# A change to a kernel

A Trainium2 kernel in raw Bass. Each change is traced through the code before it is run; then its result is given, and at the end why.

## The inputs

From the reference program:

~~~python
kernel_name = 'mk_gnn_resnorm_d4_gnn_r8_f2c5f4'
~~~

The reference program's inputs, by name, type and shape:

~~~text
x: float32 [12500, 64]
src: int32 [200000]
dst: int32 [200000]
edge_attr_64: float32 [200000, 64]
edge_type_8: int32 [200000]
edge_weight: float32 [200000]
L0_gnn_W_self: float32 [64, 64]
L0_gnn_W_neigh: float32 [64, 64]
L0_gnn_bias: float32 [64]
L1_gnn_W1: float32 [64, 64]
L1_gnn_b1: float32 [64]
L1_gnn_W2: float32 [64, 64]
L1_gnn_b2: float32 [64]
L2_gnn_W: float32 [64, 128]
L2_gnn_b: float32 [64]
L2_gnn_gamma: float32 [64]
L2_gnn_beta: float32 [64]
L3_gnn_W_self: float32 [64, 64]
L3_gnn_b_self: float32 [64]
L3_gnn_W: float32 [8, 64, 64]
L3_gnn_att_src: float32 [8, 64]
L3_gnn_att_dst: float32 [8, 64]
L3_gnn_bias: float32 [8, 64]
~~~

## The kernel

This version passes the check below. Parts that the changes do not touch are left out, as marked.

~~~python
import concourse.bass as bass
from concourse import mybir
from contextlib import ExitStack
N, E, D, R = 12500, 200000, 64, 8
P, S = 128, 8
GE = P * S
G = -(-E // GE)
EP = G * GE
Q = 4
IT = G // Q
W = 128
NW = -(-N // W)
NP = NW * W
FW = 32
BT = 7
NB = NW // BT
BC = BT * W
HB = BC // 2
TAIL = N - (NB - 1) * BC
TAIL_TILES, TAIL_ROWS = TAIL // W, TAIL % W
HROW = 72
T = EP // P
SG = G // 2
# ... lines 24 to 26 left out
H = 64
# ... lines 28 to 42 left out
def program(nc, x, src_p, dst_p, type_p, weight_p, dst_f, type_f, dst_c, dst_w, type_w, edge_attr, weights, out):
    f32, i32, i16, bf16 = mybir.dt.float32, mybir.dt.int32, mybir.dt.int16, mybir.dt.bfloat16
    ALU, ACT, AX = mybir.AluOpType, mybir.ActivationFunctionType, mybir.AxisListType
    dram = lambda n, s, d=f32: nc.dram_tensor(n, s, d, kind="Internal").ap()
    x1_d, x2_d, x3_d = dram("x1_d", (NP, D)), dram("x2_d", (NP, D)), dram("x3_d", (NP, D))
    rel_d = dram("rel_d", (NP * R, HROW))
# ... lines 49 to 52 left out
    with ExitStack() as ctx:
        sb = lambda n, s, d=f32: ctx.enter_context(nc.sbuf_tensor(n, s, d))
        ps = lambda n, s: ctx.enter_context(nc.psum_tensor(n, s, f32))
        sem = lambda n: ctx.enter_context(nc.semaphore(n))
        ident, iota = sb("ident", [128, 128]), sb("iota", [128, W])
        fine_col, node_col = sb("fine_col", [128, NP // FW]), sb("node_col", [128, NW])
        half_col = sb("half_col", [128, 2 * NW])
        rel_col = sb("rel_col", [128, R])
        wt = {n: sb("w_" + n, [128 if n == "wcat" else s[0], s[1]]) for n, s in WEIGHTS}
# ... lines 62 to 68 stand in the diff
        gat = sb("gat", [P, Q, S, HROW])
        ea = sb("ea", [P, Q, S, D])
        msg = sb("msg", [P, 2, S, HROW])
        oh = sb("oh", [P, 2, S, W])
        dstf, edge_w, typef = [sb(n, [P, G + 1, S]) for n in ("dstf", "edge_w", "typef")]
        trip, trip_s = sb("trip", [128, T * 3]), sb("trip_s", [128, T * 3])
# ... lines 75 to 78 left out
        sum_t = sb("sum_t", [128, NP + W - FW])
        deg = sb("deg", [128, NW])
        dtab = sb("dtab", [128, NW, 2 * R])
# ... lines 82 to 87 left out
        xs, xt = sb("xs", [128, 2, BT, D]), sb("xt", [128, 2, BC])
        work = sb("work", [128, 4 * LB])
        def part_of(buf, at, *shape):
            size = 1
            for n in shape:
                size *= n
            flat, names = buf[:, at:at + size], "abc"[:len(shape)]
            return flat.rearrange(f"p ({' '.join(names)}) -> p {' '.join(names)}", **dict(zip(names, shape)))
        xd = part_of(work, 0, 2, BT, D + 1)
        ya, yb = part_of(work, 910, BT, D), part_of(work, 1358, BT, D)
# ... lines 98 to 104 stand in the diff
        pair_of = lambda buf, k, s: buf[:, k, s:s + 2, :].rearrange("p s d -> p (s d)")
        trip_flat, scan_flat = trip[0:P, :], trip_s[0:P, :]
        dtab3 = trip_s[:, :].bitcast(bf16).rearrange("p (w v c k r) -> p w v c k r", w=NW, v=2, c=2, k=3)
# ... lines 108 to 110 left out
        dst16 = scan_flat[:, 2 * T:2 * T + T // 2].bitcast(i16)
        stat_i = oh[0:SG, :, :, :].rearrange("p a s w -> p (a s w)")[:, 0:2 * GE].bitcast(i32)
# ... lines 113 to 119 stand in the diff
        edge_s, self_s, best = [work[0:CR, k * LB:(k + 1) * LB] for k in range(1, 4)]
        hre = ea[:, :, :, :].rearrange("p q s d -> p (q s d)")[:, 0:2 * S * HROW]
# ... lines 122 to 138 left out
        p_all = ps("p_all", [128, 4, 512])
        p_sum, p_tr = p_all[:, 0:2, :], p_all[:, 2:4, :]
        p_a, p_b = ps("p_a", [128, 2, 512]), ps("p_b", [128, 2, 512])
# ... lines 142 to 151 stand in the diff
        s_wload, s_const, s_vconst = sem("s_wload"), sem("s_const"), sem("s_vconst")
        s_cols, s_rows, s_win = sem("s_cols"), sem("s_rows"), sem("s_win")
        s_prep, s_patch, s_sdw = sem("s_prep"), sem("s_patch"), sem("s_sdw")
        s_key, s_keyst, s_zero = sem("s_key"), sem("s_keyst"), sem("s_zero")
# ... lines 156 to 176 left out
        NS = 6
        s_tail = sem("s_tail")
        s_xs = [sem(f"s_xs{u}") for u in range(2)]
        s_xfree = [sem(f"s_xfree{n}") for n in range(NS)]
        s_tr = {n: sem(f"s_tr{n}") for n in (0, 1, 2, 4, 5)}
        s_stage = {n: sem(f"s_stage{n}") for n in (0, 1, 2, 4, 5)}
        s_mid = {n: sem(f"s_mid{n}") for n in (1, 2, 3, 5)}
        s_act = {n: sem(f"s_act{n}") for n in (1, 2, 3, 4)}
        s_mm = [sem(f"s_mm{n}") for n in range(NS)]
        s_sqrt_in, s_sqrt = sem("s_sqrt_in"), sem("s_sqrt")
# ... lines 187 to 192 stand in the diff
        s_h, s_hc = [[sem(f"{n}{k}") for k in range(4)] for n in ("s_h", "s_hc")]
        s_sd, s_block, s_redo, s_go = sem("s_sd"), sem("s_block"), sem("s_redo"), sem("s_go")
        s_more = sem("s_more")
        s_vch, s_pch = sem("s_vch"), sem("s_pch")
        s_turn = sem("s_turn")
        every_pass = [*s_idx, *s_gat, *s_free, *s_ea, *s_hest, *s_held, s_pre, s_msg, *s_oh[0], *s_oh[1], *s_oh[2],
# ... lines 199 to 205 stand in the diff
            def __init__(self, eng, s):
                self.eng, self.s, self.n = eng, s, 0
            def start(self):
                self.eng.sem_clear(self.s)
                self.n = 0
            def add(self, ins):
                ins.then_inc(self.s, 1)
                self.n += 1
            def wait(self):
                self.eng.wait_ge(self.s, self.n)
            def __call__(self, ins):
                self.add(ins)
                self.wait()
        def wait_reg(eng, s, v):
            eng.wait_ge(s, v)
            eng.sem_inc(s_turn, 1)
        def wait_for(eng, s, v):
            if isinstance(v, int):
                eng.wait_ge(s, v)
            else:
                wait_reg(eng, s, v)
# ... lines 227 to 235 left out
        def behind_the_pass(eng, step, more=0):
# ... lines 237 to 263 left out
        def two_step(eng, first, second):
            def snap(v):
                return v if isinstance(v, int) else eng.snap(v)
            first(0, 0, 0)
            with eng.Fori(0, NI - 1) as it:
                first(it, 1, snap(it * 2 + 1))
                second(it, 0, snap(it * 2))
                first(snap(it + 1), 0, snap(it * 2 + 2))
                second(it, 1, snap(it * 2 + 1))
            first(NI - 1, 1, NB - 1)
            for u in range(2):
                second(NI - 1, u, NB - 2 + u)
        def half(t):
            return slice(D * (t % 2), D * (t % 2) + D)
        def turned_tile(u, t):
            return xt[half(t), u, (t // 2) * W:(t // 2 + 1) * W]
        def h_slot(n, t, b):
            k = t // 2 % 2 * 2 + t % 2
            per = 1 if k == 3 else 2
            return k, b * per + (t // 4 + 1 + (NB * per if n == 5 else 0))
        def rows(table, b):
            return table[bass.ds(b * BC, BC), :].rearrange("(t p) d -> p t d", p=W)
# ... lines 286 to 289 left out
        def by_tile(ap, width):
            return bc(ap.unsqueeze(2), P, S, width)
        def nodes(b, width=BC, at=0):
            return bass.ds(b * BC + at, width)
# ... lines 294 to 300 stand in the diff
            sp.dma_start(stat_i, dst_f.rearrange("(a g e) -> g a e", a=2, g=SG)).then_inc(s_load[0], 16)
# ... lines 302 to 308 left out
            for name, _ in WEIGHTS:
                sp.dma_start(wt[name][0:weights[name].shape[0], :], weights[name]).then_inc(s_wload, 16)
            sp.dma_start(wt["wcat"][D:2 * D, :], weights["wcat"]).then_inc(s_wload, 16)
            for k in range(2):
                sp.dma_start(wself2[half(k), :], weights["wself"]).then_inc(s_wload, 16)
                sp.dma_start(wj2[half(k), :], weights["wj"]).then_inc(s_wload, 16)
                sp.dma_start(w12[half(k), :], weights["w1"]).then_inc(s_wload, 16)
            sp.wait_ge(s_prep, 1)
            sp.dma_start(wn66[0:D, 0:D], weights["wn"]).then_inc(s_patch, 16)
            sp.dma_start(ident_b[HROW:HROW + 1, :], brow[0:1, :]).then_inc(s_patch, 16)
# ... lines 319 to 325 stand in the diff
                wait_reg(sp, s_free[q], it + (2 + IT * n))
# ... lines 327 to 332 left out
            def dense_io(n):
                r0 = (NB - 1) * BC
                def load(u, b):
                    sp.dma_start(xs[:, u, :, :], rows(X[n], b)).then_inc(s_xs[u], 16)
                def load_last():
                    load(1, NB - 1)
# ... lines 339 to 348 stand in the diff
                    sp.dma_start(out[r0:r0 + TAIL_TILES * W, :].rearrange("(t p) d -> p t d", p=W),
                                 yo[:, 1, 0:TAIL_TILES, :]).then_inc(s_yst[1], 16)
                    sp.dma_start(out[r0 + TAIL_TILES * W:N, :], yo[0:TAIL_ROWS, 1, TAIL_TILES, :])\
                        .then_inc(s_tail, 16)
                def give(u, it, b, last=False):
                    if n == 2:
# ... lines 355 to 369 stand in the diff
                    load(u, u)
                sp.wait_ge(used, 1 + credit)
                load(0, 2)
                if n == 5:
                    sp.wait_ge(used, 2 + credit)
                    load(1, 3)
                    with sp.Fori(0, NI - 2) as it:
                        for u in range(2):
                            b = it * 2 + u
                            wait_reg(sp, used, b + (3 + credit))
                            load(u, b + 4)
                            give(u, it, b)
                else:
                    with sp.Fori(0, NI - 2) as it:
                        for u in range(2):
                            b = it * 2 + u
                            wait_reg(sp, used, b + (2 + credit))
                            load(1 - u, b + 3)
                            give(u, it, b)
                    sp.wait_ge(used, NB - 2 + credit)
                    load_last()
                for b in range(NB - 4, NB):
                    give(b % 2, b // 2, b, b == NB - 1)
                if n == 2:
                    return
# ... lines 395 to 400 stand in the diff
                    if Q <= c < 2 * BODY:
# ... lines 402 to 421 left out
                if n:
                    sp.wait_ge(s_xfree[n - 1], NB + 2)
                behind_the_pass(sp, io, Q)
                if n < 2:
                    sp.sem_inc(s_table, 1)
# ... lines 427 to 432 left out
            sp.wait_ge(s_keyst, 32)
# ... lines 434 to 441 stand in the diff
            def near(k):
# ... lines 443 to 447 left out
            sp.wait_ge(s_zero, 3)
# ... lines 449 to 472 left out
            with sp.If(out_of_order(sp)):
# ... lines 474 to 492 left out
                dense_io(1)
                first_indices(2, src_p)
# ... lines 495 to 502 stand in the diff
                    dst_row(u, u)
                with sp.Fori(0, IT - 1) as it:
# ... lines 505 to 546 left out
        def _(pool):
# ... lines 548 to 584 left out
            with pool.Fori(0, NI) as it:
                for u in range(2):
                    for piece, (lo, hi) in enumerate(((0, 4), (4, BT))):
                        k, count = h_slot(5, hi - 1, it * 2 + u)
                        wait_reg(pool, s_hc[k], count + 1)
                        width = R * D // 2
# ... lines 591 to 597 left out
        def _(act):
            def square_root(n, b, k, per):
                wait_reg(act, s_sqrt_in, b * per + (roots_upto[n] + k + 1))
                if k == per - 1:
                    nc.scalar.activation(r2[:, :], r2[:, :], ACT.Sqrt, bias=eps_col[:, 0:1], scale=1.0 / D)\
                        .then_inc(s_sqrt, 1)
                else:
                    nc.scalar.activation(r1[:, :], r1[:, :], ACT.Sqrt).then_inc(s_sqrt, 1)
            act.wait_ge(s_vconst, 1)
            nc.scalar.activation(sum_t[0:D + 2, :], bc(blank[0:D + 2, :], D + 2, NP + W - FW), ACT.Copy).then_inc(s_again_exp, 1)
            def stage_in(n, width):
                def copies(it, u, b):
                    wait_reg(act, s_mm[n], b + 1)
# ... lines 611 to 613 left out
                    wait_reg(act, s_tr[n], b + 1)
                    nc.scalar.activation(xt[0:D, u, :], p_tr_flat[0:D, 0:BC], ACT.Copy).then_inc(s_stage[n], 1)
# ... lines 616 to 622 stand in the diff
            def roots(n, per):
                at = list(roots_upto).index(n)
                nc.scalar.activation(root_table[:, at:at + 1], eps_col[:, 0:1], ACT.Sqrt)
                def take(it, u, b):
                    for k in range(per):
                        square_root(n, b, k, per)
                return take
            def shared(n):
                at = list(roots_upto).index(n)
                nc.scalar.activation(root_table[:, at:at + 1], eps_col[:, 0:1], ACT.Sqrt)
# ... lines 633 to 666 left out
            def turn2(u, b):
                wait_for(act, s_mm[2], b + 1)
                wait_for(act, s_tr[2], b + 3)
                nc.scalar.activation(stage[0:D + 1, u, :], p_tr_flat[0:D + 1, 0:BC], ACT.Copy)\
                    .then_inc(s_stage[2], 1)
# ... lines 672 to 677 left out
            def layers34():
# ... lines 679 to 703 stand in the diff
                act.dma_start(above, dtab[0:64, 1:NW, :]).then_inc(s_shifted, 16)
                act.wait_ge(s_zero, 3)
# ... lines 706 to 813 left out
        def _(pe):
            pe.wait_ge(s_const, 2)
            pe.wait_ge(s_cols, 1)
            for c in range(6):
                for a in range(2):
                    at, bank = (c % 2) * G + a * SG, p_b[0:1, 0, :] if c > 3 else p_a[0:1, c // 2, :]
# ... lines 820 to 844 left out
            def transposes(n, width, src):
                for t in range(BT):
                    ins = nc.tensor.transpose(p_tr[0:width, t // 4, (t % 4) * W:(t % 4 + 1) * W], src(t), ident[:, :])
                ins.then_inc(s_tr[n], 1)
            def tile(buf, u, t, k):
# ... lines 850 to 862 stand in the diff
                        width = pair.shape[1]
                        ins = nc.tensor.transpose(turn_bank[n][u][0:width, t // 2 * W:(t // 2 + 1) * W], pair, ident[:, :])
                    ins.then_inc(s_tr[n], 1)
                return take
# ... lines 867 to 877 stand in the diff
                wait_reg(pe, s_xfree[0], b + 1)
                for t in range(BT):
                    nc.tensor.matmul(p_a[:, u, t * D:(t + 1) * D], tile(xt, u, t, D + 1), wt["ws65"][:, :],
# ... lines 881 to 883 left out
                ins.then_inc(s_mm[0], 1)
            def layer1(it, u, b):
                wait_reg(pe, s_xs[u], it * 16 + 16 * (1 + NI * 1))
                wait_reg(pe, s_stage[1], b + 1)
                transposes(1, D, lambda t: xs[:, u, t, :])
                wait_reg(pe, s_stage[1], b + 2)
# ... lines 890 to 969 left out
            def pass2(it, c):
                j, b, u = block_of(it, c)
                if j == 3:
                    wait_for(pe, s_stage[2], b + 2)
                    wait_for(pe, s_mid[2], b + 2)
                    wait_for(pe, s_block, b + (1 + NB))
# ... lines 976 to 980 left out
                    ins.then_inc(s_mm[2], 1)
                if live(c):
                    add_up_pairs(2, it, c, lambda s: pair_of(got, c % Q, s))
                if j == 1:
                    wait_for(pe, s_act[2], b + 1)
                    wait_for(pe, s_stage[2], b + 1)
# ... lines 987 to 1011 stand in the diff
                    wait_reg(pe, s_oh[3][0], cum + k + 1)
                    w = within(first + k * 2, 2 * NW - 1)
                    table = dtab3.rearrange("p w v c k r -> p (w v) (c k r)")[:, bass.ds(w, 1), :]
                    table = table.rearrange("p a e -> p (a e)")
# ... lines 1016 to 1026 left out
            def turned(to, some_wide, at, some):
                row = some_wide[:, at:at + CH, :].rearrange("p g r -> p (g r)")
                return nc.tensor.matmul(to, row, some, start=True, stop=True)
            def lay_scores(k):
# ... lines 1031 to 1033 left out
                width = H // S
# ... lines 1035 to 1070 left out
            with pe.If(out_of_order(pe)):
# ... lines 1072 to 1088 left out
                with pe.Fori(0, NI) as it:
                    for u in range(2):
                        b = pe.snap(it * 2 + u)
                        wait_reg(pe, s_act[2], b + 1)
                        wait_reg(pe, s_stage[2], b + 1)
                        transposes(2, D + 1, lambda t: xd[:, u, t, :])
                        wait_reg(pe, s_stage[2], b + 2)
                        wait_reg(pe, s_mid[2], b + 1)
                        for h, bank in ((0, p_a), (1, p_b)):
                            nc.tensor.matmul(bank[0:D, u, 0:HB], wd65[:, :], stage[0:D + 1, u, h * HB:(h + 1) * HB],
                                             start=True, stop=False)
# ... lines 1100 to 1107 stand in the diff
                    for h in range(2):
                        wait_reg(pe, s_any_acc, g * 2 + (h + 1))
                        nc.tensor.matmul(p_a[0:1, 0, 0:HE], ones_col[:, :], any_alpha, start=True, stop=True)\
                            .then_inc(s_any_sum, 1)
                sum_pass(5, HROW, lambda it, q: wait_reg(pe, s_msg, it * Q + (2 * G + q + 1)),
                         lambda q, s: msg[:, q % 2, s, :])
            def products5(it, u, b):
                wait_reg(pe, s_stage[5], b + 2)
                wait_reg(pe, s_xfree[5], b + 2)
# ... lines 1117 to 1139 left out
        def _(dve):
            ch = Chain(dve, s_vch)
            vec = nc.vector
            def first_credits():
                for q in range(Q):
                    dve.sem_inc(s_free[q], 1)
# ... lines 1146 to 1152 stand in the diff
            first_credits()
            vec.memset(eps_col[:, :], EPS_LN)
# ... lines 1155 to 1180 left out
            for table in range(3):
                first, more, before, upto_g = (wrows[:, 2 * table, :], wrows[:, 2 * table + 1, :],
# ... lines 1183 to 1202 left out
            ch(vec.tensor_reduce(out=brow[0:1, 0:D], in_=wt["rbias"][0:1, :].rearrange("a (r d) -> a d r", r=R),
                                 op=ALU.add, axis=AX.X))
# ... lines 1205 to 1211 stand in the diff
                vec.memset(typef[:, G, :], 0.0)
                ch.add(vec.tensor_copy(typef[:, 0:G, :].rearrange("p g s -> p (g s)"), type_i))
# ... lines 1214 to 1281 left out
            def layer_norm(n, b, u):
                ch(vec.tensor_reduce(out=r2[:, :], in_=ya[:, :, :], op=ALU.add, axis=AX.X))
                ch(vec.scalar_tensor_tensor(out=ya[:, :, :], in0=bc(r2[:, :].unsqueeze(2), 128, BT, D), scalar=-1.0 / D,
                                            in1=ya[:, :, :], op0=ALU.mult, op1=ALU.add))
# ... lines 1286 to 1297 stand in the diff
            yn = p_a[:, 1, 0:BT * D].rearrange("p (t d) -> p t d", t=BT)
            at_group = {}
# ... lines 1300 to 1304 left out
            def square_sum(r):
# ... lines 1306 to 1308 left out
                dve.sem_inc(s_sqrt_in, 1)
# ... lines 1310 to 1402 left out
            def pass1(it, c):
# ... lines 1404 to 1415 left out
                if j == 2:
                    wait_for(dve, s_tr[1], b + 1)
                    vec.tensor_copy(stage[0:D, u, :], p_tr_flat[0:D, 0:BC]).then_inc(s_stage[1], 1)
                if j == 6:
                    wait_for(dve, s_mm[1], b + 3)
                    loaded(1, it, c, u)
                    ch(vec.tensor_tensor(yn, bank(p_a, 0, D), xs[:, u, :, :], ALU.add))
                    dve.sem_inc(s_xfree[1], 1)
                    centre_and_square()
                if j == 7:
# ... lines 1426 to 1431 stand in the diff
                if live(c):
                    one_hots(2, it, c)
                if j == 3:
                    wait_for(dve, s_mm[2], b + 3)
                if j == 5:
                    wait_for(dve, s_mid[2], b + 3)
                if 1 <= c <= 2 * BODY:
                    ins = add_up_pairs(2, it, c)
                    if j == 2:
                        ins.then_inc(s_block, 1)
                        wait_for(dve, s_block, b + (1 + NB))
                        ch.wait()
# ... lines 1444 to 1448 left out
                if j == 0:
                    loaded(2, it, c, u)
                    wait_for(dve, s_tr[2], b + 1)
                    dv = deg[:, bass.ds(b * BT, BT)]
                    vec.tensor_copy(xd[:, u, :, D], dv)
                    vec.tensor_tensor(xd[:, u, :, 0:D], xs[:, u, :, :], bc(dv.unsqueeze(2), 128, BT, D), ALU.mult)\
                        .then_inc(s_act[2], 1)
                if j == 1:
                    wait_for(dve, s_act[2], b + 1)
                    dve.sem_inc(s_xfree[2], 1)
# ... lines 1459 to 1464 stand in the diff
            def finish(n, p):
                def residual(it, u, b):
                    ch.start()
                    wait_reg(dve, s_mm[n], b + 3)
                    wait_reg(dve, s_xs[u], it * 16 + 16 * (1 + NI * n))
                    ch(vec.tensor_tensor(ya[:, :, :], bank(p, u, D), xs[:, u, :, :], ALU.add))
                    dve.sem_inc(s_xfree[n], 1)
# ... lines 1472 to 1482 stand in the diff
                ch(vec.reciprocal(bnm[:, 3:4], bnm[:, 2:3]))
                ch(vec.tensor_tensor(bnm[:, 3:4], bnm[:, 3:4], wt["gamma"][:, :], ALU.mult))
# ... lines 1485 to 1523 stand in the diff
                for v in range(2):
                    table = dtab_v[v].rearrange("p w (c r) -> p w c r", c=2)
                    if v == 0:
                        dve.wait_ge(s_shifted, 32)
                    for part in range(3):
# ... lines 1529 to 1534 stand in the diff
            dve.wait_ge(s_table, 4)
# ... lines 1536 to 1808 left out
            vec.memset(stage[D:HROW + 1, :, :], 1.0).then_inc(s_sum[5], 1)
            def scale_self(it, u, b, behind=None, settled=None):
                ch.start()
# ... lines 1812 to 1818 stand in the diff
                dve.sem_inc(s_xfree[5], 1)
                for t in range(BT):
                    k, count = h_slot(5, t, b)
                    wait_reg(dve, s_h[k], count)
                    vec.tensor_tensor(self_h[u][:, t, :, :], h_bank[5][k].rearrange("p (r d) -> p r d", r=R),
                                      bc(self_w[:, t, :].unsqueeze(2), 128, R, D), ALU.mult)\
                        .then_inc(s_hc[k], 1)
# ... lines 1826 to 1829 left out
                wait_reg(dve, s_hc[k], count + 1)
# ... lines 1831 to 1904 left out
~~~

## The check

Each version is built for the chip and then run in the instruction-level simulator with its race detector on. The run must end, and the outputs must be finite and agree with the reference within bounds. A version can fail by a data race, a semaphore race, a deadlock, NaN or inf, wrong values, a read of memory that it has not written, or a refusal by the build. The simulator fills memory that was never written with NaN and refuses most reads of bytes that still belong to an earlier tile.

## Change 1, to the kernel above

~~~diff
--- before.py
+++ after.py
@@ -62,7 +62,7 @@
         wn66, wj66 = sb("wn66", [D + 2, D + 2]), sb("wj66", [D + 2, D])
         wj2, w12 = sb("wj2", [2 * D, D]), sb("w12", [2 * D, D])
         wd65, wself2 = sb("wd65", [65, D]), sb("wself2", [2 * D, D])
-        sdw, brow = sb("sdw", [2 * D, 2 * R]), sb("brow", [1, HROW])
+        sdw, brow = sb("sdw", [2 * D, 4 * R]), sb("brow", [1, HROW])
         ident_b = sb("ident_b", [HROW + 1, HROW])
         eps_col, root_table = sb("eps_col", [128, 1]), sb("root_table", [128, NS_ROOTS])
         idx = sb("idx", [P, Q, S], i32)
@@ -98,7 +98,7 @@
         yo, stage = part_of(work, 1806, 2, BT, D), part_of(work, 2702, 2, BC)
         r1, r2 = sb("r1", [128, BT]), sb("r2", [128, BT])
         sd, self_w = sb("sd", [128, BT, 2 * R]), sb("self_w", [128, BT, R])
-        bn, bnm = sb("bn", [D, 25, 6]), sb("bnm", [D, 6])
+        bn, bnm = sb("bn", [D, 2 * NB, 6]), sb("bnm", [D, 6])
         tight = lambda buf, n: buf[:, :, :, :].rearrange("p q s c -> p (q s c)")[:, 0:n * S * D]\
             .rearrange("p (q s d) -> p q s d", q=n, s=S)
         got, msg_d = tight(gat, Q), tight(msg, 2)
@@ -113,7 +113,7 @@
         stat_i = stat_i.rearrange("p (a e) -> p a e", a=2)
         self_h = [part_of(buf, 0, BT, R, D) for buf in (trip, trip_s)]
         self_y = [part_of(buf, BT * R * D, BT, D) for buf in (trip, trip_s)]
-        hst = sum_t[:, 0:2 * BT * R * HROW].rearrange("p (u t r c) -> p u t r c", u=2, t=BT, r=R)
+        hst = [part_of(buf, 0, BT, R, HROW) for buf in (trip_s, trip)]
         score = part_of(trip, 0, G + 2, 2, S)
         near_dst, near_type = dtab[:, :, :].rearrange("p w c -> p (w c)")[0:CR, 0:LB], trip[0:CR, 3168:3168 + LB]
         near_dst_i, near_type_i = near_dst.bitcast(i32), near_type.bitcast(i32)
@@ -142,10 +142,10 @@
         p_tr_flat = p_tr[:, :, :].rearrange("p a c -> p (a c)")
         cont = p_all[0:CR, 1:4, :].rearrange("p a c -> p (a c)")[:, 0:LB]
         numbers = p_b[0:P, 1, 512 - W:512]
-        turn_bank = {4: [p_tr[:, 0, :], p_tr[:, 1, :]], 5: [p_a[:, 0, :], p_b[:, 1, :]]}
+        turn_bank = {4: [p_tr[:, 0, :], p_tr[:, 0, :]], 5: [p_a[:, 0, :], p_b[:, 1, :]]}
         h_bank = {4: [p_a[:, 0, :], p_a[:, 1, :], p_b[:, 0, :], p_b[:, 1, :]],
                   5: [p_sum[:, 0, :], p_sum[:, 1, :], p_tr[:, 0, :], p_tr[:, 1, :]]}
-        sd_bank = [p_sum[:, k, 0:(BT + 1 - k) // 2 * 2 * R].rearrange("p (t c) -> p t c", c=2 * R) for k in range(2)]
+        sd_bank = p_tr[:, 1, 0:BT * 2 * R].rearrange("p (t c) -> p t c", c=2 * R)
         y_bank = [p_a[:, 1, 0:4 * HROW].rearrange("p (t c) -> p t c", c=HROW),
                   p_b[:, 0, 0:3 * HROW].rearrange("p (t c) -> p t c", c=HROW)]
         s_load = [sem(f"s_load{k}") for k in range(4)]
@@ -187,6 +187,7 @@
         roots_upto = {0: 0, 1: 2 * NB, 3: 3 * NB, 5: 4 * NB}
         s_y = {n: sem(f"s_y{n}") for n in (0, 1, 3, 4, 5)}
         s_yst = [sem(f"s_yst{u}") for u in range(2)]
+        s_relst = [sem(f"s_relst{u}") for u in range(2)]
         s_yfree = {n: sem(f"s_yfree{n}") for n in (0, 1, 3, 4, 5)}
         s_table = sem("s_table")
         s_bn, s_bnr = sem("s_bn"), sem("s_bnr")
@@ -199,7 +200,7 @@
                       *s_oh[3], *s_oh[5], *s_agg, *s_sum.values(), s_scan_copy, *s_drow, s_drused, s_shifted,
                       s_near, s_scores, s_laid, s_evict, s_leaky, s_gap, s_exp, s_parts, s_back, s_alpha, s_more, s_zero,
                       *s_xs, *s_xfree, *s_tr.values(), *s_stage.values(), *s_mid.values(), *s_act.values(), *s_mm,
-                      s_sqrt_in, s_sqrt, *s_y.values(), *s_yst, *s_yfree.values(), s_table, s_bn, s_bnr,
+                      s_sqrt_in, s_sqrt, *s_y.values(), *s_yst, *s_relst, *s_yfree.values(), s_table, s_bn, s_bnr,
                       *s_h, *s_hc, s_sd, s_block]
         block = ctx.enter_context(nc.Block())
         class Chain:
@@ -294,7 +295,8 @@
         X = [x, x1_d, x2_d, x2_d, x3_d, x3_d]
         Y = {0: x1_d, 1: x2_d, 3: x3_d, 5: out}
         NI = NB // 2
-        stored = {0: 0, 1: 1, 3: 2, 4: 3, 5: 4}
+        stored = {0: 0, 1: 1, 3: 2, 5: 3}
+        turn_loads = {0: 0, 1: 1, 2: 2, 3: 3, 5: 4}
         @block.sync
         def _(sp):
             flat = "p g s -> p (g s)"
@@ -319,7 +321,7 @@
             sp.dma_start(wd65[D:D + 1, :], weights["b2"]).then_inc(s_patch, 16)
             def store_keys():
                 sp.wait_ge(s_key, 1)
-                sp.dma_start(sdw[D:2 * D, :], sdw[0:D, :]).then_inc(s_patch, 16)
+                sp.dma_start(sdw[D:2 * D, 2 * R:4 * R], sdw[0:D, 0:2 * R]).then_inc(s_patch, 16)
                 sp.dma_start(key_d[:, 0:G, :].rearrange(flat), src_i).then_inc(s_keyst, 16)
                 sp.dma_start(dst16_d[0:EP].rearrange("(p t) -> p t", p=P), dst16).then_inc(s_keyst, 16)
             def refill(n, q, it, source):
@@ -339,10 +341,6 @@
                 def store(u, it, b):
                     if n in Y:
                         sp.dma_start(rows(Y[n], b), yo[:, u, :, :]).then_inc(s_yst[u], 16)
-                    elif n == 4:
-                        sp.dma_start(rel_d[bass.ds(b * BC * R, BC * R), :]
-                                     .rearrange("(t p r) c -> p t (r c)", p=W, r=R),
-                                     hst[:, u, :, :, :].rearrange("p t r c -> p t (r c)")).then_inc(s_yst[u], 16)
                 def store_last():
                     if Y.get(n) is not out:
                         return store(1, NI - 1, NB - 1)
@@ -355,15 +353,13 @@
                         return
                     wait = wait_reg if not isinstance(b, int) else (lambda e, s, v: e.wait_ge(s, v))
                     wait(sp, s_y[n], b + 1)
-                    if n == 4:
-                        wait(sp, s_act[n], b + 1)
                     if last:
                         store_last()
                     else:
                         store(u, it, b)
                     wait(sp, s_yst[u], it * 16 + 16 * (1 + NI * stored[n]))
                     sp.sem_inc(s_yfree[n], 1)
-                used, credit = (s_tr[4], 0) if n == 4 else (s_xfree[n], 2)
+                used, credit = s_xfree[n], 2
                 if n:
                     sp.wait_ge(s_xfree[n - 1], NB + 2)
                 for u in range(2):
@@ -395,6 +391,51 @@
                 if n == 5:
                     sp.wait_ge(s_tail, 16)
                 sp.sem_inc(s_table, 1)
+            def relations_io():
+                def load(u, b):
+                    sp.dma_start(xs[:, u, :, :], rows(X[3], b)).then_inc(s_xs[u], 16)
+                def keep_rows(u, it, b):
+                    wait_for(sp, s_y[3], b + 1)
+                    sp.dma_start(rows(Y[3], b), yo[:, u, :, :]).then_inc(s_yst[u], 16)
+                    wait_for(sp, s_yst[u], it * 16 + 16 * (1 + NI * stored[3]))
+                    sp.sem_inc(s_yfree[3], 1)
+                def keep_relations(u, b):
+                    wait_for(sp, s_y[4], b + 1)
+                    wait_for(sp, s_act[4], b + 1)
+                    sp.dma_start(rel_d[bass.ds(b * BC * R, BC * R), :].rearrange("(t p r) c -> p t (r c)", p=W, r=R),
+                                 hst[u].rearrange("p t r c -> p t (r c)")).then_inc(s_relst[u], 16)
+                def relations_kept(u, it):
+                    wait_for(sp, s_relst[u], it * 16 + 16)
+                    sp.sem_inc(s_yfree[4], 1)
+                sp.wait_ge(s_xfree[2], NB + 2)
+                for u in range(2):
+                    load(u, u)
+                keep_rows(0, 0, 0)
+                sp.wait_ge(s_xfree[3], 3)
+                load(0, 2)
+                def step(it, u, b):
+                    keep_rows(1 - u, it + u, b + 1)
+                    wait_for(sp, s_xfree[3], b + 4)
+                    load(1 - u, b + 3)
+                    keep_relations(u, b)
+                step(0, 0, 0)
+                step(0, 1, 1)
+                relations_kept(0, 0)
+                with sp.Fori(1, NI - 2) as it:
+                    for u in range(2):
+                        step(it, u, it * 2 + u)
+                        relations_kept(1 - u, it - 1 + u)
+                for b in range(NB - 4, NB):
+                    it, u = b // 2, b % 2
+                    if b + 3 < NB:
+                        step(it, u, b)
+                    else:
+                        if b + 1 < NB:
+                            keep_rows(1 - u, it + u, b + 1)
+                        keep_relations(u, b)
+                    relations_kept(1 - u, it - 1 + u)
+                relations_kept(1, NI - 1)
+                sp.sem_inc(s_table, 2)
             def pass_io(n):
                 def io(it, c):
                     d, q = c - Q, c % Q
@@ -434,8 +475,7 @@
             first_attributes()
             pass_io(1)
             pass_io(2)
-            dense_io(3)
-            dense_io(4)
+            relations_io()
             def dst_row(u, g):
                 sp.dma_start(drow[:, u, :], dst16_d[bass.ds(g * GE, GE)].unsqueeze(0).to_broadcast([128, GE]))\
                     .then_inc(s_drow[u], 16)
@@ -495,8 +535,8 @@
                 with sp.Fori(0, IT - 1) as it:
                     for q in range(Q):
                         refill(2, q, it, src_p)
-                for n in (2, 3, 4):
-                    dense_io(n)
+                dense_io(2)
+                relations_io()
                 first_indices(3, key_d)
                 sp.wait_ge(s_zero, 3)
                 for u in range(2):
@@ -616,7 +656,7 @@
                 return copies
             def take_turned(n, u, b):
                 pairs = BT // 2 * W
-                wait_reg(act, s_tr[n], b + 1)
+                wait_for(act, s_tr[n], b + (3 if n == 4 else 1))
                 nc.scalar.activation(xt[:, u, 0:pairs], turn_bank[n][u][:, 0:pairs], ACT.Copy)
                 nc.scalar.activation(xt[0:D, u, pairs:pairs + W], turn_bank[n][u][0:D, pairs:pairs + W], ACT.Copy)\
                     .then_inc(s_stage[n], 1)
@@ -679,25 +719,42 @@
                 act.wait_ge(s_bn, 1)
                 nc.scalar.activation(bnm[:, 2:3], bnm[:, 1:2], ACT.Sqrt, bias=eps_col[0:D, 0:1]).then_inc(s_bnr, 1)
                 act.wait_ge(s_bn, 2)
-                def scale_shift(it, u, b):
-                    wait_reg(act, s_mid[3], b + 1)
+                shared(3)
+                def scale_shift(u, b):
+                    wait_for(act, s_mm[3], b + 1)
                     nc.scalar.activation(stage[0:D, u, :], sum_t[0:D, nodes(b)], ACT.Identity,
                                          bias=bnm[:, 4:5], scale=bnm[:, 3:4]).then_inc(s_act[3], 1)
-                two_step(act, scale_shift, roots(3, 1))
-                act.wait_ge(s_zero, 1)
-                def turned(it, u, b):
-                    wait_reg(act, s_mm[4], b + 1)
+                def turned(u, b):
+                    wait_for(act, s_mm[4], b + 1)
                     take_turned(4, u, b)
-                def even_tiles(it, u, b):
-                    wait_reg(act, s_yfree[4], b + 1)
-                    for t in range(0, BT, 2):
+                def some_tiles(u, b, tiles):
+                    for t in tiles:
                         k, count = h_slot(4, t, b)
-                        wait_reg(act, s_h[k], count)
-                        nc.scalar.activation(hst[:, u, t, :, 0:D], h_bank[4][k].rearrange("p (r d) -> p r d", r=R), ACT.Copy)\
+                        wait_for(act, s_h[k], count)
+                        nc.scalar.activation(hst[u][:, t, :, 0:D], h_bank[4][k].rearrange("p (r d) -> p r d", r=R), ACT.Copy)\
                             .then_inc(s_hc[k], 1)
-                    wait_reg(act, s_hc[k], count + 1)
+                    return k, count
+                def step(u, b, more=2):
+                    if more > 1:
+                        scale_shift(u, b + 2)
+                    wait_for(act, s_yfree[4], b + 1)
+                    some_tiles(u, b, (0, 1, 2))
+                    if more:
+                        square_root(3, b + 1, 0, 1)
+                    k, count = some_tiles(u, b, (4, 5, 6))
+                    wait_for(act, s_hc[k], count + 1)
                     act.sem_inc(s_act[4], 1)
-                two_step(act, turned, even_tiles)
+                    if more:
+                        turned(1 - u, b + 1)
+                for b in range(2):
+                    scale_shift(b, b)
+                square_root(3, 0, 0, 1)
+                turned(0, 0)
+                with act.Fori(0, NI - 1) as it:
+                    for u in range(2):
+                        step(u, act.snap(it * 2 + u))
+                step(0, NB - 2, 1)
+                step(1, NB - 1, 0)
                 act.wait_ge(s_zero, 2)
                 below, above = dtab_v[1][0:64, :, :], dtab_v[1][64:128, 0:NW - 1, :]
                 act.dma_start(below, dtab[64:128, :, :]).then_inc(s_shifted, 16)
@@ -850,13 +907,13 @@
                 return buf[0:k, u, t * W:(t + 1) * W]
             def turn_rows(n):
                 def take(it, u, b):
-                    wait_reg(pe, s_xs[u], it * 16 + 16 * (1 + NI * n))
+                    wait_reg(pe, s_xs[u], it * 16 + 16 * (1 + NI * turn_loads[n]))
                     wait_reg(pe, s_stage[n], b + 1)
                     transposes(n, D, lambda t: xs[:, u, t, :])
                 return take
             def turn_pairs(n):
                 def take(it, u, b):
-                    wait_reg(pe, s_xs[u], it * 16 + 16 * (1 + NI * n))
+                    wait_reg(pe, s_xs[u], it * 16 + 16 * (1 + NI * turn_loads[n]))
                     wait_reg(pe, s_stage[n], b + 1)
                     for t in range(0, BT, 2):
                         pair = xs[:, u, t:min(t + 2, BT), :].rearrange("p t d -> p (t d)")
@@ -867,11 +924,11 @@
             def all_relations(n, u, b, lo=0, hi=BT):
                 for t in range(lo, hi):
                     k, count = h_slot(n, t, b)
-                    wait_reg(pe, s_hc[k], count)
+                    wait_for(pe, s_hc[k], count)
                     nc.tensor.matmul(h_bank[n][k], turned_tile(u, t), wt["wcat"][half(t), :], start=True, stop=True)\
                         .then_inc(s_h[k], 1)
                 if hi == BT:
-                    wait_reg(pe, s_h[k], count)
+                    wait_for(pe, s_h[k], count)
                     pe.sem_inc(s_mm[n], 1)
             def products0(it, u, b):
                 wait_reg(pe, s_stage[0], b + 2)
@@ -987,25 +1044,44 @@
                     transposes(2, D + 1, lambda t: xd[:, u, t, :])
             for take in (pass0, pass1, pass2):
                 behind_the_pass(pe, take)
-            def layer3():
-                with pe.Fori(0, NI) as it:
+            def relations():
+                def turn_hidden(u, b):
+                    wait_for(pe, s_mid[3], b + 3)
+                    wait_for(pe, s_xfree[3], b + 1)
+                    for t in range(BT):
+                        ins = nc.tensor.transpose(p_sum[:, u, t * D:(t + 1) * D], tile(stage, u, t, D), ident[0:D, 0:D])
+                    ins.then_inc(s_mm[3], 1)
+                def turn_rows3(u, b):
+                    wait_for(pe, s_y[3], b + 1)
+                    wait_for(pe, s_stage[4], b + 1)
+                    for t in range(0, BT, 2):
+                        pair = yo[:, u, t:min(t + 2, BT), :].rearrange("p t d -> p (t d)")
+                        width = pair.shape[1]
+                        ins = nc.tensor.transpose(turn_bank[4][u][0:width, t // 2 * W:(t // 2 + 1) * W], pair, ident[:, :])
+                    ins.then_inc(s_tr[4], 1)
+                def products4(u, b):
+                    wait_for(pe, s_stage[4], b + 2)
+                    wait_for(pe, s_xfree[4], b + 2)
+                    for t in range(0, BT, 2):
+                        n = min(2, BT - t)
+                        ins = nc.tensor.matmul(sd_bank[:, t:t + n, :].rearrange("p t c -> p (t c)"),
+                                               xt[0:n * D, u, t // 2 * W:(t // 2 + 1) * W], sdw[0:n * D, 0:n * 2 * R],
+                                               start=True, stop=True)
+                    ins.then_inc(s_sd, 1)
+                    all_relations(4, u, b)
+                for b in range(2):
+                    turn_hidden(b, b)
+                turn_rows3(0, 0)
+                with pe.Fori(0, NI - 1) as it:
                     for u in range(2):
                         b = pe.snap(it * 2 + u)
-                        wait_reg(pe, s_mid[3], b + 3)
-                        wait_reg(pe, s_xfree[3], b + 1)
-                        for t in range(BT):
-                            ins = nc.tensor.transpose(p_b[:, u, t * D:(t + 1) * D], tile(xt, u, t, D), ident[0:D, 0:D])
-                        ins.then_inc(s_mm[3], 1)
-            layer3()
-            def products4(it, u, b):
-                wait_reg(pe, s_stage[4], b + 2)
-                wait_reg(pe, s_xfree[4], b + 2)
-                for t in range(BT):
-                    ins = nc.tensor.matmul(sd_bank[t % 2][:, t // 2, :], turned_tile(u, t), sdw[half(t), :],
-                                           start=True, stop=True)
-                ins.then_inc(s_sd, 1)
-                all_relations(4, u, b)
-            two_step(pe, turn_pairs(4), products4)
+                        products4(u, b)
+                        turn_rows3(1 - u, b + 1)
+                        turn_hidden(u, b + 2)
+                products4(0, NB - 2)
+                turn_rows3(1, NB - 1)
+                products4(1, NB - 1)
+            relations()
             def look(t):
                 first, cnt, cum = group_windows(pe, 2, t)
                 with pe.Fori(0, cnt) as k:
@@ -1100,8 +1176,7 @@
                             ins = nc.tensor.matmul(bank[0:D, u, 0:HB], wj66[:, :], sum_t[0:D + 2, nodes(b, HB, h * HB)],
                                                    start=False, stop=True)
                         ins.then_inc(s_mm[2], 1)
-                layer3()
-                two_step(pe, turn_pairs(4), products4)
+                relations()
                 with pe.Fori(0, G) as g:
                     look(g)
                 with pe.Fori(0, G) as g:
@@ -1146,7 +1221,7 @@
                 for group, credit in ((s_xfree, 2), (s_mm, 2), (s_stage.values(), 1), (s_yfree.values(), 2)):
                     for s in group:
                         dve.sem_inc(s, credit)
-                for s in (s_tr[2], s_mid[2], s_mid[3]):
+                for s in (s_tr[2], s_tr[4], s_mid[2], s_mid[3]):
                     dve.sem_inc(s, 2)
                 for k in range(4):
                     dve.sem_inc(s_hc[k], 1)
@@ -1205,7 +1280,8 @@
             ch(vec.tensor_tensor(brow[0:1, 0:D], brow[0:1, 0:D], wt["bself"][0:1, :], ALU.add))
             dve.sem_inc(s_prep, 1)
             dve.wait_ge(s_sdw, 1)
-            ch(vec.tensor_copy(sdw[0:D, :].rearrange("d (c r) -> d c r", c=2),
+            ch(vec.memset(sdw[:, :], 0.0))
+            ch(vec.tensor_copy(sdw[0:D, 0:2 * R].rearrange("d (c r) -> d c r", c=2),
                                p_tr[0:D, 0, 0:2 * R].rearrange("d (r c) -> d c r", c=2)))
             def keys():
                 dve.wait_ge(s_load[3], 48)
@@ -1286,12 +1362,12 @@
                 ch(vec.tensor_tensor(yb[:, :, :], ya[:, :, :], ya[:, :, :], ALU.mult))
                 ch(vec.tensor_reduce(out=r2[:, :], in_=yb[:, :, :], op=ALU.add, axis=AX.X))
                 dve.sem_inc(s_sqrt_in, 1)
-                wait_reg(dve, s_sqrt, b * (2 if n == 0 else 1) + (roots_upto[n] + (2 if n == 0 else 1)))
+                wait_for(dve, s_sqrt, b * (2 if n == 0 else 1) + (roots_upto[n] + (2 if n == 0 else 1)))
                 ch(vec.reciprocal(r2[:, :], r2[:, :]))
-                wait_reg(dve, s_yfree[n], b + 1)
+                wait_for(dve, s_yfree[n], b + 1)
                 vec.tensor_tensor(yo[:, u, :, :], ya[:, :, :], bc(r2[:, :].unsqueeze(2), 128, BT, D), ALU.mult)\
                     .then_inc(s_y[n], 1)
-                wait_reg(dve, s_y[n], b + 1)
+                wait_for(dve, s_y[n], b + 1)
             def bank(p, u, width):
                 return p[:, u, 0:BT * width].rearrange("p (t d) -> p t d", t=BT)
             dve.wait_ge(s_load[2], 16)
@@ -1426,6 +1502,12 @@
                     square_sum(r2)
                 if j == 9:
                     normal_rows(1, 1, b, u)
+            def moments(b, last):
+                for k in range(2):
+                    width = TAIL - HB if last and k else HB
+                    ins = vec.bn_stats(out=bn[:, bass.ds(b * 2 + k, 1), :].rearrange("d a c -> d (a c)"),
+                                       in_=sum_t[0:D, nodes(b, width, k * HB)])
+                ch(ins)
             def pass2(it, c):
                 j, b, u = block_of(it, c)
                 ch.start()
@@ -1459,6 +1541,8 @@
                 if j == 4:
                     vec.tensor_copy(sum_t[0:D, nodes(b, HB)], p_a[0:D, 0, 0:HB])
                     vec.tensor_copy(sum_t[0:D, nodes(b, HB, HB)], p_b[0:D, 0, 0:HB]).then_inc(s_mid[2], 1)
+                if j == 5:
+                    moments(b, isinstance(b, int) and b == NB - 1)
             for n, width, take in ((0, D + 2, pass0), (1, D, pass1), (2, D, pass2)):
                 start_pass(n, width)
                 behind_the_pass(dve, take)
@@ -1472,11 +1556,7 @@
                     layer_norm(n, b, u)
                 return residual
             def layers34():
-                dve.wait_ge(s_mid[2], NB + 2)
                 ch.start()
-                for c in range(25):
-                    ch.add(vec.bn_stats(out=bn[:, c, :], in_=sum_t[0:D, c * (N // 25):(c + 1) * (N // 25)]))
-                ch.wait()
                 ch(vec.bn_aggr(out=bnm[:, 0:2], in_=bn[:, :, :].rearrange("d c k -> d (c k)")))
                 dve.sem_inc(s_bn, 1)
                 dve.wait_ge(s_bnr, 1)
@@ -1485,39 +1565,52 @@
                 ch(vec.tensor_tensor(bnm[:, 4:5], bnm[:, 0:1], bnm[:, 3:4], ALU.mult))
                 ch(vec.tensor_tensor(bnm[:, 4:5], wt["beta"][:, :], bnm[:, 4:5], ALU.subtract))
                 dve.sem_inc(s_bn, 1)
-                def leaky(it, u, b):
-                    wait_reg(dve, s_act[3], b + 1)
-                    vec.scalar_tensor_tensor(out=xt[0:D, u, :], in0=stage[0:D, u, :], scalar=0.01,
+                for u in range(2):
+                    ch(vec.memset(hst[u][:, :, :, D + 1:HROW], 0.0))
+                dve.sem_inc(s_zero, 1)
+                def leaky(u, b):
+                    wait_for(dve, s_act[3], b + 1)
+                    vec.scalar_tensor_tensor(out=stage[0:D, u, :], in0=stage[0:D, u, :], scalar=0.01,
                                              in1=stage[0:D, u, :], op0=ALU.mult, op1=ALU.max).then_inc(s_mid[3], 1)
-                two_step(dve, leaky, finish(3, p_b))
-                ch.start()
-                dve.wait_ge(s_y[3], NB)
-                for u in range(2):
-                    ch(vec.memset(hst[:, u, :, :, D + 1:HROW], 0.0))
-                dve.sem_inc(s_zero, 1)
-                with dve.Fori(0, NI) as it:
+                def new_rows(u, it, b):
+                    ch.start()
+                    wait_for(dve, s_mm[3], b + 3)
+                    wait_for(dve, s_xs[u], it * 16 + 16 * (1 + NI * 3))
+                    ch(vec.tensor_tensor(ya[:, :, :], bank(p_sum, u, D), xs[:, u, :, :], ALU.add))
+                    dve.sem_inc(s_xfree[3], 1)
+                    wait_for(dve, s_tr[4], b + 1)
+                    layer_norm(3, b, u)
+                def relations(u, b):
+                    ch.start()
+                    wait_for(dve, s_sd, b + 1)
+                    ch(vec.tensor_copy(sd[:, :, :], sd_bank))
+                    dve.sem_inc(s_xfree[4], 1)
+                    wait_for(dve, s_yfree[4], b + 1)
+                    table = dtab[:, bass.ds(b * BT, BT), :]
+                    ch.add(vec.tensor_copy(hst[u][:, :, :, D], sd[:, :, 0:R]))
+                    ch.add(vec.tensor_copy(table[:, :, 0:R], sd[:, :, R:2 * R]))
+                    ch(vec.tensor_tensor(sd[:, :, 0:R], sd[:, :, 0:R], sd[:, :, R:2 * R], ALU.add))
+                    ch(vec.scalar_tensor_tensor(out=table[:, :, R:2 * R], in0=sd[:, :, 0:R], scalar=0.2,
+                                                in1=sd[:, :, 0:R], op0=ALU.mult, op1=ALU.max))
+                    k, count = h_slot(4, 3, b)
+                    wait_for(dve, s_h[k], count)
+                    vec.tensor_copy(hst[u][:, 3, :, 0:D], h_bank[4][k].rearrange("p (r d) -> p r d", r=R))\
+                        .then_inc(s_hc[k], 1)
+                    wait_for(dve, s_hc[k], count + 1)
+                    dve.sem_inc(s_y[4], 1)
+                for b in range(2):
+                    leaky(b, b)
+                new_rows(0, 0, 0)
+                with dve.Fori(0, NI - 1) as it:
                     for u in range(2):
                         b = dve.snap(it * 2 + u)
-                        ch.start()
-                        wait_reg(dve, s_sd, b + 1)
-                        for k in range(2):
-                            ch.add(vec.tensor_copy(sd[:, k:BT:2, :], sd_bank[k]))
-                        ch.wait()
-                        dve.sem_inc(s_xfree[4], 1)
-                        wait_reg(dve, s_yfree[4], b + 1)
-                        for t in range(1, BT, 2):
-                            k, count = h_slot(4, t, b)
-                            wait_reg(dve, s_h[k], count)
-                            vec.tensor_copy(hst[:, u, t, :, 0:D], h_bank[4][k].rearrange("p (r d) -> p r d", r=R))\
-                                .then_inc(s_hc[k], 1)
-                        table = dtab[:, bass.ds(b * BT, BT), :]
-                        ch.add(vec.tensor_copy(hst[:, u, :, :, D], sd[:, :, 0:R]))
-                        ch.add(vec.tensor_copy(table[:, :, 0:R], sd[:, :, R:2 * R]))
-                        ch(vec.tensor_tensor(sd[:, :, 0:R], sd[:, :, 0:R], sd[:, :, R:2 * R], ALU.add))
-                        ch(vec.scalar_tensor_tensor(out=table[:, :, R:2 * R], in0=sd[:, :, 0:R], scalar=0.2,
-                                                    in1=sd[:, :, 0:R], op0=ALU.mult, op1=ALU.max))
-                        wait_reg(dve, s_hc[k], count + 1)
-                        dve.sem_inc(s_y[4], 1)
+                        leaky(u, b + 2)
+                        new_rows(1 - u, it + u, dve.snap(b + 1))
+                        relations(u, b)
+                new_rows(1, NI - 1, NB - 1)
+                relations(0, NB - 2)
+                relations(1, NB - 1)
+                dve.wait_ge(s_yfree[4], NB + 1)
                 ch.start()
                 ch(vec.memset(dtab_v[1], 0.0))
                 dve.sem_inc(s_zero, 1)
@@ -1529,6 +1622,7 @@
                         ch(vec.tensor_copy(dtab3[:, :, v, :, part, :], table))
                         if part < 2:
                             ch(vec.tensor_tensor(table, table, dtab3[:, :, v, :, part, :], ALU.subtract))
+                dve.wait_ge(s_yfree[4], NB + 2)
                 ch(vec.memset(trip_flat, 0.0))
                 dve.sem_inc(s_zero, 1)
             layers34()
@@ -1812,7 +1906,7 @@
                 wait_reg(dve, s_mid[5], b + 1)
                 for k in range(2):
                     ch.add(vec.tensor_scalar(self_w[:, k:BT:2, :], y_bank[k][:, :, D:HROW], -1.0, 1.0, ALU.mult, ALU.add))
-                wait_reg(dve, s_xs[u], it * 16 + 16 * (1 + NI * 5))
+                wait_reg(dve, s_xs[u], it * 16 + 16 * (1 + NI * turn_loads[5]))
                 for k in range(2):
                     ch.add(vec.tensor_tensor(self_y[u][:, k:BT:2, :], xs[:, u, k:BT:2, :], y_bank[k][:, :, 0:D], ALU.add))
                 ch.wait()
~~~

### Trace

1. Hunks in order.
 - `sdw` widens to 32 columns.
 - `bn` goes to 28 records.
 - `hst` moves from `sum_t` to `[trip_s, trip]`.
 - `turn_bank[4]` becomes one bank (`p_tr[:, 0]`); `sd_bank` becomes `p_tr[:, 1, 0:112]`.
 - `s_relst` is new, and also listed in `every_pass`.
 - `stored[5]` becomes 3, and `turn_loads` is new.
 - The sdw DMA target shifts to columns 16:32.
 - `dense_io` loses n == 4; `relations_io` replaces `dense_io(3)` and `(4)`, also in the redo branch.
 - ACT, PE and DVE get a fused layer 3+4 loop.
 - `s_tr[4]` gains credit 2.
 - A memset of `sdw` is added.
 - `layer_norm` uses `wait_for`.
 - `moments` runs in `pass2` at j == 5, and the bulk `bn_stats` loop leaves `layers34`.

2. Constants: NW=98, NB=14, NI=7, BC=896, HB=448, TAIL=852, T=1568. `trip` has 4704 columns; one `hst` slot takes 7*8*72=4032, so it fits. SBUF grows by 64 bytes for `sdw` and 72 for `bn`, which is small.

3. Block-diagonal `sdw`. The memset writes zeros everywhere, then columns 0:16 of rows 0:64, each through `ch(...)`. The DMA into rows 64:128, columns 16:32 follows `sp.wait_ge(s_key, 1)`. For a pair, K=128 and the output is 32 columns, tile t then t+1. For t=6, n=1, only `xt[0:64]` and `sdw[0:64, 0:16]` are used. All matmuls share one bank with `start=True`, but none accumulates, so clearing the written bits costs nothing. The values are right.

4. PSUM. `turn_hidden` uses `p_sum[:, u]`, the row turns bank `p_tr[:, 0]`, the scores `p_tr[:, 1]`, the relations `p_a` and `p_b`. The Trainium skill says two engines on one bank and quadrant collide, whatever the address. So each bank needs a guard.
 - `p_tr[:, 0]`: PE waits `s_stage[4] >= b+1` (credit 1), so block 1 waits for ACT's copy of block 0. ACT waits `s_tr[4] >= b+3` (credit 2).
 - `p_tr[:, 1]`: PE waits `s_xfree[4] >= b+2`; block 1 needs 3, which DVE raises after its `sd` copy.
 - `p_sum[:, u]`: `s_xfree[3] >= b+1` means `new_rows(b-2)` has read it; DVE waits `s_mm[3] >= b+3`.
 - The h banks: b=0, t=4 waits `s_hc[0] >= 2`, ACT's copy of tile 0; tile 3 alone uses slot 3, copied by DVE, so b=1 waits 2.
 All four are closed by those counts.

5. SBUF reuse.
 - `stage[u]`: ACT waits `s_mm[3] >= b+1`, so block b-2 has been transposed. DVE's leaky step is in place, then PE waits `s_mid[3] >= b+3`.
 - `xt[u]`: `s_mm[4] >= b+1` frees it from products b-2.
 - `yo[u]`: PE now reads it as well as the store DMA. `new_rows` waits `s_tr[4] >= b+1`, rows b-2 turned, and `layer_norm` waits `s_yfree[3] >= b+1`, rows b-2 stored. Both readers are covered.

6. SP counts. `s_yst[0]` after layers 0 and 1 is 14*16=224; the first wait is 16*(1+7*2)=240. Layer 5 then starts at 16*(1+21), matching 21 stores. `s_xs` has four users before layer 5, matching `turn_loads[5]` = 4. Rows: `keep_rows(0,0,0)`, then steps keep b+1; b=10 loads block 13, b=11 and 12 keep rows 12 and 13. `relations_kept` runs (0,0), then (1, it-1) and (0, it) through the loop, ending (0,6), (1,6): fourteen in order. `s_table` receives 2, as the two removed calls gave.

7. Does the fused loop deadlock? First trip, b=0: ACT scales block 2 (`s_mm[3] >= 3`, from `turn_hidden(0)`), copies tiles 0, 1, 2, then waits for the root of block 1. DVE reaches `new_rows(1)` after `leaky(2)`; it needs only `turn_hidden(1)` and the load of block 1, both before products. PE may stop at tile 6 or 5 meanwhile, and resumes once ACT copies. DVE then takes tile 3. `turn_rows3(1,1)` has `s_y[3] >= 2`, and `turn_hidden(0,2)` needs `s_mid[3] >= 5` and `s_xfree[3] >= 3`, both met.
 Middle trip, b=2: `s_yfree[4] >= 3` comes from `relations_kept(0,0)` after SP's step for b=1, which needs blocks 0 and 1 only; rows 3 have been loaded in step 0. SP's `keep_rows` of 3 waits on DVE's `new_rows(3)`, which precedes `relations(2)`.
 Last: ACT does 12 with the root of 13 and `turned(1,13)`; PE and DVE match. No cycle appears.

8. Step 7's aside on tile 6 or 5 is loose: with tiles 0, 1, 2 copied, slots 0 to 2 are free for 4, 5, 6, so PE does not stop there at all. The conclusion stands.

9. Tables over the old `hst`. `dtab3` overlays `trip_s`, which is `hst[0]`. DVE waits `s_yfree[4] >= NB + 1` = 15 = 2+13, so blocks 0 to 12 are stored, the last of slot 0 among them. `trip` is zeroed after `s_yfree[4] >= NB + 2`. SP's `keep_relations(1,13)` precedes `relations_kept(0,6)`, so ACT's last tile copy is also behind the 15th. The earlier store of `dst16` from `trip_s` is closed by `sp.wait_ge(s_keyst, 32)` before `pass_io(1)`. `s_zero` still counts 1, 2, 3.

10. `moments`. At j == 5 the wait `s_mid[2] >= b+3` precedes it, so the `sum_t` copies are complete; for b=13 that is 16, the removed wait's value. The two ops write records 2b and 2b+1; `ch(ins)` waits on the second, and the Trainium skill calls the VectorE queue strict FIFO. The last width is 852-448=404, and the total is 13*896+852=12500. It depends on `isinstance(b, int)` for block 13. `behind_the_pass` is left out; `wait_for` accepts ints because some steps are unrolled, and dense work lags the edge groups, so block 13 plausibly lands there. Unequal counts need `bn_aggr` to weight them; its record of six carries that, but no printed line proves it.

11. The redo branch. PE there runs its own layer 2 loop, then `relations()`. `moments` is called only in `pass2`, and DVE's redo lines are left out and unchanged, so they cannot call the new function directly. If the branch runs a separate loop and then `layers34`, `bn` would hold the first attempt's statistics. That matters only when `out_of_order` is true; whether the drawn inputs set it is not printed.

12. Weighing. On the main path every wait agrees with its increments. The riskiest new access is `dtab3` written over `hst[0]`, closed by `dve.wait_ge(s_yfree[4], NB + 1)`. The remaining doubts are wrong values, from stale statistics in the redo or an untrimmed tail, and neither is shown to be met. The forecast is a pass.

Verdict before the run: it passes the check (chance of passing: 77 in 100).

### Result

The version passed the check. It also gave the right result on a Trainium2 chip.

## Why change 1 passed

A near version failed with a data race:

~~~text
PsumBankConflict: PSUM bank conflict (core 0): PE WRITE(p_all) and the earlier PE WRITE(p_all) both use PSUM bank 3, partitions 0-31, and nothing orders them: the earlier instruction is PE instruction #3876 and engine PE is only synchronized with PE instructions through #3875. PSUM collision: two Tensor Engine matmuls from different row tiles (stationary operands at SBUF partitions 0 and 64, tiling mode 64x128) write the same PSUM bank quadrant (partitions 0-127 and 0-127) without ordering. The PE array runs different row tiles of one tiling mode concurrently; on trn2 this is NRT error 1004 (PSUM_COLLISION) at 4 or more fp32 columns per matmul and silently wrong sums at 1-2 columns.
[cut]
~~~

From that version to this one (the hunks that bear on the fault; one other is left out):

~~~diff
--- before.py
+++ after.py
@@ -63,5 +63,5 @@
         wj2, w12 = sb("wj2", [2 * D, D]), sb("w12", [2 * D, D])
         wd65, wself2 = sb("wd65", [65, D]), sb("wself2", [2 * D, D])
-        sdw, brow = sb("sdw", [2 * D, 2 * R]), sb("brow", [1, HROW])
+        sdw, brow = sb("sdw", [2 * D, 4 * R]), sb("brow", [1, HROW])
         ident_b = sb("ident_b", [HROW + 1, HROW])
         eps_col, root_table = sb("eps_col", [128, 1]), sb("root_table", [128, NS_ROOTS])
@@ -322,5 +322,5 @@
             def store_keys():
                 sp.wait_ge(s_key, 1)
-                sp.dma_start(sdw[D:2 * D, :], sdw[0:D, :]).then_inc(s_patch, 16)
+                sp.dma_start(sdw[D:2 * D, 2 * R:4 * R], sdw[0:D, 0:2 * R]).then_inc(s_patch, 16)
                 sp.dma_start(key_d[:, 0:G, :].rearrange(flat), src_i).then_inc(s_keyst, 16)
                 sp.dma_start(dst16_d[0:EP].rearrange("(p t) -> p t", p=P), dst16).then_inc(s_keyst, 16)
@@ -1063,6 +1063,9 @@
                     wait_for(pe, s_stage[4], b + 2)
                     wait_for(pe, s_xfree[4], b + 2)
-                    for t in range(BT):
-                        ins = nc.tensor.matmul(sd_bank[:, t, :], turned_tile(u, t), sdw[half(t), :], start=True, stop=True)
+                    for t in range(0, BT, 2):
+                        n = min(2, BT - t)
+                        ins = nc.tensor.matmul(sd_bank[:, t:t + n, :].rearrange("p t c -> p (t c)"),
+                                               xt[0:n * D, u, t // 2 * W:(t // 2 + 1) * W], sdw[0:n * D, 0:n * 2 * R],
+                                               start=True, stop=True)
                     ins.then_inc(s_sd, 1)
                     all_relations(4, u, b)
@@ -1278,5 +1281,6 @@
             dve.sem_inc(s_prep, 1)
             dve.wait_ge(s_sdw, 1)
-            ch(vec.tensor_copy(sdw[0:D, :].rearrange("d (c r) -> d c r", c=2),
+            ch(vec.memset(sdw[:, :], 0.0))
+            ch(vec.tensor_copy(sdw[0:D, 0:2 * R].rearrange("d (c r) -> d c r", c=2),
                                p_tr[0:D, 0, 0:2 * R].rearrange("d (r c) -> d c r", c=2)))
             def keys():
~~~

The riskiest place is the score bank. The old kernel split odd and even tiles over two banks by `sd_bank[t % 2]`, so each row half of `sdw[half(t), :]` kept its own bank. The change puts all seven tiles into `p_tr[:, 1, 0:BT * 2 * R]`, which is bank 3 of `p_all`.

The near version still ran `turned_tile(u, t)` against `sdw[half(t), :]`, so successive matmuls started at partitions 0 and 64. The message names those row tiles, bank 3 and two PE writes with nothing ordering them. Its instruction ids are not mapped to tiles, but the near version's alternating `half(t)` loop writes bank 3 from both of the start partitions that it names.

The rule stands in the message and in the Trainium skill's PSUM page: TensorE writes from different row tiles of one tiling mode into one bank and quadrant collide, and queue order does not prevent it.

The passing version contracts a pair through `xt[0:n * D, ...]` and `sdw[0:n * D, 0:n * 2 * R]`. Every score matmul now starts at partition 0: K=128 for tiles 0, 2 and 4, K=64 for tile 6. The zeroed, block-diagonal `sdw` keeps the two tiles' columns apart. The h banks stay safe because `h_slot` keeps tile parity fixed per bank. The near version was not run on a chip.

The trace in hindsight. The forecast was right. Step 3 decided the values, since it established the block-diagonal `sdw`, but it and step 4 never asked about TensorE against TensorE. Step 4's "All four are closed by those counts" covers only other engines.

Step 7 is false twice. "it needs only `turn_hidden(1)` and the load of block 1": `layer_norm` also waits `s_sqrt`, which ACT gives for block 1 after tiles 0, 1, 2 of block 0, so the products of those tiles come first. "which needs blocks 0 and 1 only": SP's step for b=1 keeps rows 2 and waits `s_xfree[3]` at 5, hence `new_rows` of block 2. Neither makes a cycle. Its "tile 6 or 5" was corrected in step 8.

Step 10 guessed at the left-out `behind_the_pass`; the pass bears that tail out only within the check's bounds. Step 11's redo stays open.

To carry over. When matmuls that took separate PSUM banks are merged into one, check the start partition and the tiling mode of each stationary operand: different row tiles of one tiling mode must not write one bank and quadrant unordered, and TensorE queue order does not count.
